# A change to a kernel

A Trainium2 kernel in raw Bass. Each change is traced through the code before it is run; then its result is given, and at the end why.

## The inputs

From the reference program:

~~~python
kernel_name = 'mk_xattn_ffn_d4_seqx_r8_a59b2f'
~~~

The reference program's inputs, by name, type and shape:

~~~text
x: float32 [32, 128, 128]
ctx_1024: float32 [32, 128, 128]
L0_xattn_Wg: float32 [128, 8]
L0_xattn_bg: float32 [8]
L0_xattn_W1: float32 [8, 128, 512]
L0_xattn_b1: float32 [8, 512]
L0_xattn_W2: float32 [8, 512, 128]
L0_xattn_b2: float32 [8, 128]
L0_ffn_centroids: float32 [8, 128]
L0_ffn_routing_bias: float32 [8]
L0_ffn_Wfc_r: float32 [8, 512, 128]
L0_ffn_Wproj_r: float32 [8, 128, 512]
L0_ffn_Wfc_sh: float32 [2, 512, 128]
L0_ffn_Wproj_sh: float32 [2, 128, 512]
L1_xattn_Wq: float32 [128, 128]
L1_xattn_bq: float32 [128]
L1_xattn_Wk: float32 [128, 128]
L1_xattn_bk: float32 [128]
L1_xattn_Wv: float32 [128, 128]
L1_xattn_bv: float32 [128]
L1_xattn_Wo: float32 [128, 128]
L1_xattn_bo: float32 [128]
L1_ffn_gate_w: float32 [8, 128]
L1_ffn_fc1_w: float32 [8, 512, 128]
L1_ffn_fc1_b: float32 [8, 1, 512]
L1_ffn_fc2_w: float32 [8, 512, 128]
L1_ffn_fc2_b: float32 [8, 1, 128]
L2_xattn_w_concat: float32 [128, 128]
L2_ffn_weight: float32 [128, 128]
L2_ffn_bias: float32 [128]
L3_xattn_Wq: float32 [16, 128, 8]
L3_xattn_Wk: float32 [16, 128, 8]
L3_xattn_Wv: float32 [16, 128, 8]
L3_xattn_Wo: float32 [128, 128]
L3_ffn_router_w: float32 [32, 128]
L3_ffn_router_bias: float32 [32]
L3_ffn_gate_w: float32 [32, 128, 128]
L3_ffn_up_w: float32 [32, 128, 128]
L3_ffn_down_w: float32 [32, 128, 128]
L3_ffn_sgate_w: float32 [512, 128]
L3_ffn_sup_w: float32 [512, 128]
L3_ffn_sdown_w: float32 [128, 512]
~~~

## The kernel

This version passes the check below. Parts that the changes do not touch are left out, as marked.

~~~python
from contextlib import ExitStack
import numpy as np
import concourse.bass as bass
from concourse import mybir
F32 = mybir.dt.float32
F32R = mybir.dt.float32r
BF16 = mybir.dt.bfloat16
F16 = mybir.dt.float16
FP8 = mybir.dt.float8e4
U32 = mybir.dt.uint32
I32 = mybir.dt.int32
ALU = mybir.AluOpType
ACT = mybir.ActivationFunctionType
AX = mybir.AxisListType
D = 128
TILES = 32
N = TILES * D
CH = 512
CHUNKS = N // CH
# ... lines 20 to 33 left out
        self.sem, self.base, self.per, self.slots = sem, base, per, slots
        self.credit = per * slots
    def done(self, i):
        return i * self.per + (self.base + self.per * (1 + self.slots))
# ... lines 38 to 41 left out
        self.sem, self.count = sem, 0
# ... lines 43 to 50 left out
    def sb(self, name, shape, dt=F32, ctx=None):
        return (ctx or self.ctx).enter_context(self.nc.sbuf_tensor(name, shape, dt))
    def ps(self, name, ctx, shape=(128, CH), dt=F32):
        return ctx.enter_context(self.nc.psum_tensor(name, list(shape), dt))
    def counter(self, name, items, per=1, slots=2):
        if name not in self.counters:
            self.counters[name] = [self.ctx.enter_context(self.nc.semaphore(f"s_{name}")), 0]
        sem, base = self.counters[name]
        self.counters[name][1] += (items + slots) * per
        return Counter(sem, base, per, slots)
# ... lines 61 to 72 left out
def setup_phase(k, x, ctxT, router_w, router_b, logits, turned_bias):
    nc = k.nc
    with ExitStack() as here:
        stage = k.sb("ctx_stage", [128, 2, CH], F32, here)
# ... lines 77 to 87 left out
        kept = k.counter("kept", CHUNKS)
# ... lines 89 to 94 left out
        def _(sp):
# ... lines 96 to 102 left out
            with sp.Fori(0, PAIRS) as it:
                for u in range(2):
# ... lines 105 to 109 left out
                    sp.dma_start(stage[:, u], ctxT[:, cols(c)]).then_inc(arrived[u].sem, 16)
# ... lines 111 to 116 left out
        def _(pool):
# ... lines 118 to 127 left out
        def _(act):
# ... lines 129 to 132 left out
        def _(dve):
# ... lines 134 to 136 left out
            with dve.Fori(0, PAIRS) as it:
                for u in range(2):
                    c = it * 2 + u
                    dve.wait_ge(arrived[u].sem, arrived[u].done(it))
                    hi, lo = (k.context[:, cols(c, TPC), part, :] for part in range(2))
                    tok = stage[:, u].rearrange("p (t q) -> p t q", q=D)
                    dve.tensor_copy(hi, tok).then_inc(high.sem, 1)
                    dve.wait_ge(high.sem, high.done(c))
                    dve.tensor_tensor(lo, tok, hi.bitcast(F32), ALU.subtract).then_inc(low.sem, 1)
                    dve.wait_ge(scored.sem, scored.done(c))
                    dve.tensor_tensor(
                        logits[:, cols(c, TPC * 8)].rearrange("p (t e) -> p t e", e=8),
                        ps[u][:, :TPC * 8].rearrange("p (t e) -> p t e", e=8),
                        br[:].unsqueeze(1).to_broadcast([128, TPC, 8]), ALU.add).then_inc(kept.sem, 1)
        @block.tensor
        def _(pe):
# ... lines 153 to 159 left out
            with pe.Fori(0, PAIRS) as it:
                for u in range(2):
                    c = it * 2 + u
                    pe.wait_ge(arrived[u].sem, arrived[u].done(it))
                    pe.wait_ge(kept.sem, kept.free(c))
# ... lines 165 to 170 left out
def add_rows(k, dve, got, brought, weighed, c, count):
    for m in range(TPC * count):
# ... lines 173 to 178 left out
        dve.scalar_tensor_tensor(k.X[:, cols(i, D)], got[:, t, cols(j, D)], k.gates[:, j, i:i + 1],
                                 k.X[:, cols(i, D)], ALU.mult, ALU.add).then_inc(weighed.sem, 1)
def norm_phase(k, name, add_y=False, routed=0, add_xn=False, router=None, quant=None, rows=False, columns=True, send=0, top=0, arrives=None, pairs=PAIRS):
# ... lines 182 to 185 left out
    with ExitStack() as here:
# ... lines 187 to 196 left out
        psa = [k.ps(f"{name}_psa{u}", here) for u in range(2)]
# ... lines 198 to 216 left out
        kept = k.counter("kept", chunks_here * bool(router or quant))
# ... lines 218 to 245 left out
        if n_loads or routed:
            @block.sync
            def _(sp):
# ... lines 249 to 267 left out
        def _(act):
# ... lines 269 to 282 left out
            with act.Fori(0, pairs) as it:
# ... lines 284 to 294 left out
                if quant:
                    for u in range(2):
                        c = it * 2 + u
                        act.wait_ge(scored.sem, scored.done(c))
                        act.wait_ge(kept.sem, kept.free(c))
                        act.activation(o16[:, u], psl[u][:], ACT.Copy).then_inc(rounded.sem, 1)
        @block.tensor
        def _(pe):
            for s in (returned, turned, scored):
                pe.nop().then_inc(s.sem, s.credit)
            if turns:
# ... lines 306 to 318 left out
                for i2 in range(pairs // 2):
                    for w in range(2):
# ... lines 321 to 328 left out
                        for u in range(2):
                            c = i2 * 4 + (2 * w + u)
                            if router:
                                pe.wait_ge(taken.sem, taken.done(c))
                                pe.wait_ge(kept.sem, kept.free(c))
# ... lines 334 to 341 left out
        if add_xn:
            @block.gpsimd
            def _(pool):
# ... lines 345 to 351 left out
        if send:
            @block.gpsimd
            def _(pool):
# ... lines 355 to 359 left out
        def _(dve):
# ... lines 361 to 374 left out
            for it in range(pairs):
                chunks = [(u, it * 2 + u) for u in range(2)]
                if add_y:
                    for u, c in chunks:
                        dve.wait_ge(returned.sem, returned.done(c))
                        dve.tensor_tensor(k.X[:, cols(c)], k.X[:, cols(c)], psa[u][:], ALU.add).then_inc(added.sem, 1)
# ... lines 381 to 417 left out
            def split(w):
# ... lines 419 to 431 left out
                if quant:
                    for u, c in chunks:
                        dve.wait_ge(rounded.sem, rounded.done(c))
                        dve.tensor_scalar(k.Y[:, cols(c)], o16[:, u], bq[:], None, ALU.add).then_inc(kept.sem, 1)
                if router:
                    for u, c in chunks:
                        dve.wait_ge(scored.sem, scored.done(c))
                        out = logits[:, cols(c, TPC * E)]
                        if br_dram is None:
                            dve.tensor_copy(out, psl[u][:, :TPC * E]).then_inc(kept.sem, 1)
                        else:
                            dve.tensor_tensor(out.rearrange("p (t e) -> p t e", e=E),
                                                       psl[u][:, :TPC * E].rearrange("p (t e) -> p t e", e=E),
                                                       br[:].unsqueeze(1).to_broadcast([128, TPC, E]), ALU.add) \
                                                           .then_inc(kept.sem, 1)
# ... lines 447 to 469 left out
def route_phase(k, name, E, top, logits, rule, blocks, size=CH, bias=None, cap=None, send=0, blank=False):
# ... lines 471 to 476 left out
    with ExitStack() as here:
# ... lines 478 to 486 left out
        before = k.sb(f"{name}_before", [128, 128], BF16, here)
# ... lines 488 to 515 left out
        curved = k.counter("curved", curves)
# ... lines 517 to 531 left out
        if blank:
            @block.sync
            def _(sp):
# ... lines 535 to 537 left out
        if bias is not None:
            @block.sync
            def _(sp):
# ... lines 541 to 544 left out
        def _(pool):
# ... lines 546 to 571 left out
        def _(act):
            act.nop().then_inc(curved.sem, curved.credit)
            act.wait_ge(shifted.sem, shifted.done(0))
            if rule == "sigmoid":
                act.activation(val[:], logits[:], ACT.Sigmoid)
                act.activation(work[:], eq[:], ACT.Sigmoid).then_inc(curved.sem, 1)
                act.wait_ge(shifted.sem, shifted.done(1))
                act.activation(tops[:], tops[:], ACT.Exp).then_inc(curved.sem, 1)
            elif rule == "logits" or sort:
                act.activation(tops[:], tops[:], ACT.Exp).then_inc(curved.sem, 1)
            else:
                act.activation(val[:], eq[:], ACT.Exp).then_inc(curved.sem, 1)
        @block.tensor
        def _(pe):
# ... lines 586 to 589 left out
            for b in range(banks):
                lo, hi = b * per, min(E, b * per + per)
# ... lines 592 to 602 left out
        def _(dve):
# ... lines 604 to 607 left out
            if rule == "sigmoid":
# ... lines 609 to 611 left out
                dve.wait_ge(curved.sem, curved.done(0))
            elif rule == "softmax" and not sort:
                link(dve, dve.tensor_reduce(red[:], v3(logits[:]), AX.X, ALU.max))
                dve.tensor_tensor(v3(eq[:]), v3(logits[:]), spread(red[:], E), ALU.subtract).then_inc(shifted.sem, 1)
                dve.wait_ge(curved.sem, curved.done(0))
                link(dve, dve.tensor_reduce(red[:], v3(val[:]), AX.X, ALU.add))
                link(dve, dve.reciprocal(red[:], red[:]))
                link(dve, dve.tensor_tensor(v3(work[:]), v3(val[:]), spread(red[:], E), ALU.mult))
            elif not sort:
# ... lines 621 to 634 left out
            for j in range(0 if sort else top):
# ... lines 636 to 638 left out
                link(dve, dve.tensor_tensor(v3(eq[:]), v3(eq[:]), rev[:].unsqueeze(1).to_broadcast([128, TILES, E]),
                                            ALU.mult))
                link(dve, dve.tensor_reduce(red[:], v3(eq[:]), AX.X, ALU.max))
                link(dve, dve.tensor_tensor(v3(picks[:, j]), v3(eq[:]), spread(red[:], E), ALU.is_equal))
                link(dve, dve.tensor_scalar(k.rows[:, :, D + 4 + j], red[:], -1.0, float(E), ALU.mult, ALU.add))
                if j + 1 < top:
                    link(dve, dve.scalar_tensor_tensor(work[:], picks[:, j], -BIG, work[:], ALU.mult, ALU.add))
# ... lines 646 to 653 left out
            if rule == "sigmoid":
                dve.wait_ge(masks_ready.sem, masks_ready.done(0))
                for j in range(top):
                    link(dve, dve.tensor_tensor(eq[:], val[:], picks[:, j], ALU.mult))
                    link(dve, dve.tensor_reduce(tops[:, j], v3(eq[:]), AX.X, ALU.add))
            if rule != "softmax" or sort:
# ... lines 660 to 663 left out
                dve.wait_ge(curved.sem, curved.done(1 if last else 0))
# ... lines 665 to 667 left out
            link(dve, dve.tensor_tensor(k.gates[:, :top], tops[:], red[:].unsqueeze(1).to_broadcast([128, top, TILES]),
                                        ALU.mult))
            dve.wait_ge(counted.sem, counted.done(0))
            for b in range(banks):
                part = slice(b * CH, min(E * L, b * CH + CH))
                n = part.stop - part.start
                link(dve, dve.tensor_tensor_scan(cum[:, part], chain_mask[:, part], ps_all[b][:, :n], 0.0,
                                                 ALU.mult, ALU.add))
# ... lines 676 to 679 left out
            if cap is None:
# ... lines 681 to 684 left out
                link(dve, dve.tensor_tensor_scan(upto[:], ones[:, :E], nblk[:], 0.0, ALU.mult, ALU.add))
                link(dve, dve.tensor_tensor(nblk[:], upto[:], nblk[:], ALU.subtract))
                link(dve, dve.tensor_scalar(first_row[:], nblk[:], float(size), None, ALU.mult))
                link(dve, dve.tensor_tensor(ends[:], first_row[:], total, ALU.add))
            else:
                link(dve, dve.tensor_scalar(ends[:], total, float(cap), None, ALU.min))
                link(dve, dve.tensor_tensor(ends[:], first_row[:], ends[:], ALU.add))
                link(dve, dve.tensor_scalar(nblk[:], first_row[:], 1.0 / size, None, ALU.mult))
# ... lines 693 to 697 left out
            for j in range(top):
                if cap is not None:
                    mine = row[:].rearrange("p (e j t) -> p j t e", j=top, t=TILES)[:, j]
                    link(dve, dve.tensor_tensor(v3(eq[:]), v3(picks[:, j]), valid[:, j], ALU.mult))
# ... lines 702 to 704 left out
                link(dve, dve.tensor_tensor(v3(eq[:]), v3(picks[:, j]), mine, ALU.mult))
                link(dve, dve.tensor_reduce(at[:, j], v3(eq[:]), AX.X, ALU.add))
            if cap is not None:
                link(dve, dve.tensor_tensor(k.gates[:, :top], k.gates[:, :top], ok[:], ALU.mult))
                link(dve, dve.tensor_tensor(at[:], at[:], spare[:], ALU.subtract))
                link(dve, dve.tensor_tensor(at[:], at[:], ok[:], ALU.mult))
# ... lines 711 to 718 left out
            link(dve, dve.tensor_tensor(begun[:], begun[:], ends[:], ALU.mult))
            link(dve, dve.tensor_reduce(tab[:, 1:2], begun[:], AX.X, ALU.add))
            link(dve, dve.scalar_tensor_tensor(tab[:, 1:2], here_b, -float(size), tab[:, 1:2], ALU.mult, ALU.add))
            link(dve, dve.tensor_scalar(diag[:, 0], k.ident[:], tab[:, 0:1], None, ALU.mult))
            dve.tensor_scalar(diag[:, 1], k.ident[:], tab[:, 1:2], None, ALU.mult).then_inc(tabled.sem, 1)
            dve.wait_ge(spread_out.sem, spread_out.done(0))
            link(dve, dve.tensor_copy(k.expert_at[:, :blocks], ps_tab[:, :blocks]))
            link(dve, dve.tensor_scalar(k.expert_of[:, :blocks], ps_tab[:, :blocks], float(E - 1), None, ALU.min))
# ... lines 727 to 730 left out
def moe_phase(k, name, kind, E, top, blocks, w_dram, bias=None, shared=0, fixed=0, sent_before=0, blank=False):
    nc = k.nc
    FT = 4
    WC = 2 * FT * D
    UP = FT * D
    HB = 2 * CH
    B = 256
# ... lines 738 to 745 left out
    with ExitStack() as here:
        raw = k.sb(f"{name}_raw", [128, RAW, WC], F32, here)
        xr = k.select[:, :2 * ROWS_IN * TPB * DW].bitcast(F32).rearrange("p (s t d) -> p s t d", s=ROWS_IN, d=DW)
        xt = k.sb(f"{name}_xt", [128, 2, B], F32, here)
# ... lines 750 to 757 left out
        if shared:
            wh = k.sb(f"{name}_wh", [128, shared, WC], F32R, here)
            wl = k.sb(f"{name}_wl", [128, shared, WC], F32R, here)
# ... lines 761 to 767 left out
            first = k.counter("first_product", 2 * steps)
            acted = k.counter("acted", 2 * steps)
            hsplit = k.counter("h_split", 2 * steps)
            second = k.counter("second_product", steps)
# ... lines 772 to 782 left out
        kept = k.counter("x_kept", blocks, slots=0)
# ... lines 784 to 791 left out
        def _(sp):
            if blank:
                sp.wait_ge(k.b2_turned.sem, k.b2_turned.done(1))
            def fetch_weights(n):
# ... lines 796 to 800 left out
                elif n < shared:
                    sp.wait_ge(low.sem, low.done(n))
                e = n if fixed else sp.value_load(k.expert_of[0:1, n:n + 1], min_val=0, max_val=E - 1)
                sp.dma_start(raw[:, v], w_dram[:, bass.ds(e * WC, WC)]).then_inc(w_in[v].sem, 16)
                if bias:
                    sp.dma_start(b1[:, v], bias[0][:, bass.ds(e * FT, FT)]).then_inc(w_in[v].sem, 16)
                    sp.dma_start(b2[:, v], bias[1][bass.ds(e * D, D)].partition_broadcast(128)) \
# ... lines 808 to 815 left out
            for n in range(shared):
                sp.dma_start(raw[:, n], w_dram[:, (E + n) * WC:(E + n + 1) * WC]).then_inc(s_in.sem, 16)
# ... lines 818 to 836 left out
        def _(pool):
            send_rows(k, pool, k.rows, top, sent.sem, range(sent_before, TILES))
            for b in range(blocks):
                pool.wait_ge(placed.sem, placed.done(b))
                pool.wait_ge(b_out.sem, b_out.done(b))
                for i in range(TPB):
                    n = b * TPB + i
                    pool.indirect_dma_start(k.out_rows[:], bass.IndirectOffsetOnAxis(ap=k.ids[:, n:n + 1], axis=0),
# ... lines 845 to 848 left out
        def _(pe):
            def shared_up(t):
# ... lines 851 to 853 left out
                for p in range(2):
# ... lines 855 to 858 left out
                    last.then_inc(first.sem, 1)
            def shared_down(t):
# ... lines 861 to 863 left out
                for p in range(2):
                    pe.wait_ge(hsplit.sem, hsplit.done(2 * t + p))
                    for f in range(2):
                        m = 2 * p + f
                        w = slice(UP + m * D, UP + m * D + D)
# ... lines 869 to 871 left out
                last.then_inc(second.sem, 1)
            def turn_back(o):
                pe.wait_ge(evac.sem, evac.done(o))
                pe.wait_ge(zout.sem, zout.free(o))
                for i in range(TPC):
                    last = pe.transpose(psz[:, D * i:D * i + D], ys[:, o % 2, D * i:D * i + D], k.ident[:])
                last.then_inc(zturned.sem, 1)
            if shared:
                for s in (first, second, zturned):
# ... lines 881 to 889 left out
            def turn(b):
                pe.wait_ge(x_in[b % ROWS_IN].sem, x_in[b % ROWS_IN].done(b // ROWS_IN))
                if b > 0:
                    pe.wait_ge(kept.sem, kept.done(b - 1))
                for i in range(TPB):
                    last = pe.transpose(pst[:, D * i:D * i + D], xr[:, b % ROWS_IN, i, :D], k.ident[:])
                last.then_inc(turned.sem, 1)
            def up(b):
                n = load_of(b)
                pe.wait_ge(w_in[n % RAW].sem, w_in[n % RAW].done(n // RAW))
                pe.wait_ge(kept.sem, kept.done(b))
                for p in range(2):
                    if b >= 2:
                        pe.wait_ge(b_acted.sem, b_acted.done(2 * (b - 2) + p))
                    elif shared:
                        pe.wait_ge(acted.sem, acted.done(2 * steps - 1))
                    for f in range(2 * p, 2 * p + 2):
                        last = pe.matmul(psu[b % 2][:, f * B:f * B + B], raw[:, n % RAW, f * D:f * D + D],
                                         xt[:, b % 2], start=True, stop=True)
                    last.then_inc(b_first.sem, 1)
            def down(b):
# ... lines 911 to 914 left out
                elif shared:
                    pe.wait_ge(evac.sem, evac.done(CHUNKS - 1))
                for i in range(TPB):
                    for f in range(FT):
                        last = pe.matmul(psy[b % 2][:, D * i:D * i + D], hf[:, b % 2, f * B + D * i:f * B + D * i + D],
                                         raw[:, v, UP + f * D:UP + f * D + D], start=f == 0, stop=f == FT - 1)
                last.then_inc(b_second.sem, 1)
            turn(0)
            up(0)
            turn(1)
            for b in range(blocks):
                if b + 2 < blocks:
                    turn(b + 2)
# ... lines 928 to 931 left out
        def _(act):
            def shared_curve(t):
                for p in range(2):
                    act.wait_ge(first.sem, first.done(2 * t + p))
                    act.wait_ge(hsplit.sem, hsplit.free(2 * t + p))
                    act.wait_ge(second.sem, second.free(t))
# ... lines 938 to 965 left out
        def _(dve):
# ... lines 967 to 972 left out
            def evacuate(o):
                dve.wait_ge(second.sem, second.done((o + 1) * shared - 1))
# ... lines 975 to 996 left out
            def keep_x(b):
# ... lines 998 to 1000 left out
                dve.tensor_copy(xt[:, b % 2], pst[:, :B]).then_inc(kept.sem, 1)
# ... lines 1002 to 1029 left out
def gated_phase(k, name, E, top, w_dram, shared, router, logits, out):
    nc = k.nc
    WC = 3 * D
    UP = 2 * D
    HALF = TILES // 2
    W = HALF * E
    NT = -(-(HALF * D * top // D + E - 1) // 2) * 2
    NP = NT // 2
    FIRST = 8192 // WC
    steps = CHUNKS * shared
    pre = steps // 2
    AHEAD = 2
    XIN, YOUT, GOT = 6, 4, 16
    PARTS = HALF
    with ExitStack() as here:
        wres = k.sb(f"{name}_experts", [128, E * WC], F32, here)
        raw = k.sb(f"{name}_raw", [128, shared, WC], F32, here)
        wh = k.sb(f"{name}_wh", [128, shared, WC], F32R, here)
        wl = k.sb(f"{name}_wl", [128, shared, WC], F32R, here)
        gate = k.sb(f"{name}_gate", [128, 2, CH], F32, here)
        hf = k.sb(f"{name}_hf", [128, 2, CH], F32, here)
        hh = k.sb(f"{name}_hh", [128, 4, CH], F32R, here)
        hl = k.sb(f"{name}_hl", [128, 4, CH], F32R, here)
        ys = k.sb(f"{name}_ys", [128, 2, CH], F32, here)
# ... lines 1054 to 1061 stand in the diff
        eq = k.sb(f"{name}_eq", [128, W], F32, here)
        bits = k.sb(f"{name}_bits", [128, W], BF16, here)
        cum = k.sb(f"{name}_cum", [128, W], F32, here)
        row = k.sb(f"{name}_row", [128, W], F32, here)
        chain_mask = k.sb(f"{name}_chain", [128, W], F32, here)
        best8 = k.sb(f"{name}_best8", [128, HALF, 8], F32, here)
# ... lines 1068 to 1075 left out
        before = k.sb(f"{name}_before", [128, 128], BF16, here)
# ... lines 1077 to 1087 left out
        var = k.sb(f"{name}_var", [128, HALF], F32, here)
        std = k.sb(f"{name}_std", [128, HALF], F32, here)
        rstd = k.sb(f"{name}_rstd", [128, HALF], F32, here)
        xs = ys
        psa = [k.ps(f"{name}_psa{u}", here, (128, 2 * CH)) for u in range(2)]
        psb = [k.ps(f"{name}_psb{u}", here, (128, 2 * CH)) for u in range(2)]
# ... lines 1094 to 1100 stand in the diff
        var_eps = k.counter("var_eps", 1, slots=0)
        rooted = k.counter("rooted", 1, slots=0)
        normed = k.counter("normed", len(late), slots=0)
        n_turned = k.counter("turned", len(late), slots=0)
        taken = k.counter("taken", len(late), slots=0)
        xhigh = k.counter("high", len(late), slots=0)
        xlow = k.counter("low", len(late), slots=0)
        scored = k.counter("scored", len(late), slots=0)
        n_kept = k.counter("kept", len(late), slots=0)
# ... lines 1110 to 1115 left out
        exped = k.counter("curved", 2, slots=0)
# ... lines 1117 to 1125 left out
        first = k.counter("first_product", steps)
# ... lines 1127 to 1130 left out
        second = k.counter("second_product", steps, slots=4)
        evac = k.counter("y_evacuated", CHUNKS)
        zturned = k.counter("y_turned", CHUNKS)
        zout = k.counter("y_kept", CHUNKS, slots=1)
        x_in = [k.counter(f"x_in{v}", 2 * NP // XIN, 16, slots=0) for v in range(XIN)]
        y_out = [k.counter(f"tile_out{v}", 2 * NP // YOUT, 16, slots=0) for v in range(YOUT)]
        turned = k.counter("x_turned", 2 * NT, slots=0)
        kept = k.counter("x_kept", 2 * NT, slots=0)
# ... lines 1139 to 1146 stand in the diff
        weighed = k.counter("row_weighed", 2 * HALF * top, slots=0)
        finished = k.counter("chunk_finished", CHUNKS, slots=0)
        stored = k.counter("chunk_stored", CHUNKS, 16, slots=0)
        block = here.enter_context(nc.Block())
        def v3(ap):
            return ap.rearrange("p (t e) -> p t e", e=E)
        def by_expert(ap):
            return ap.rearrange("p (t e) -> p e t", e=E)
# ... lines 1155 to 1162 stand in the diff
            c, m = divmod(g, TPC * top)
            j, t = divmod(m, TPC)
            return c * TPC + t, j
        @block.sync
        def _(sp):
            sp.dma_start(wr[:], router[0]).then_inc(r_in.sem, 16)
            sp.dma_start(br[:], router[1].partition_broadcast(128)).then_inc(r_in.sem, 16)
            for n in range(shared):
                sp.dma_start(raw[:, n], w_dram[:, (E + n) * WC:(E + n + 1) * WC]).then_inc(w_in.sem, 16)
                sp.wait_ge(w_in.sem, w_in.done(n))
            sp.dma_start(wres[:, :FIRST * WC], w_dram[:, :FIRST * WC]).then_inc(res_in.sem, 16)
            sp.wait_ge(known.sem, known.done(1))
            sp.dma_start(wres[:, FIRST * WC:], w_dram[:, FIRST * WC:E * WC]).then_inc(res_in.sem, 16)
            def fetch(q):
# ... lines 1177 to 1180 left out
                sp.dma_start(xr[:, q % XIN], k.in_rows[q * UP:(q + 1) * UP, :D].rearrange("(t p) d -> p t d", p=D)) \
# ... lines 1182 to 1184 left out
            for q in range(2 * NP):
                if q + XIN < 2 * NP:
                    fetch(q + XIN)
                sp.wait_ge(ykept.sem, ykept.done(2 * q + 1))
                sp.dma_start(k.out_rows[q * UP:(q + 1) * UP].rearrange("(t p) d -> p t d", p=D), yr[:, q % YOUT]) \
# ... lines 1190 to 1195 left out
        def _(pool):
# ... lines 1197 to 1206 left out
            for h in range(2):
                pool.wait_ge(routed.sem, routed.done(h))
                for i in range(h * HALF, h * HALF + HALF):
                    for j in range(top):
                        pool.indirect_dma_start(k.in_rows[:],
                                                bass.IndirectOffsetOnAxis(ap=k.sent_to[:, j, i:i + 1], axis=0),
                                                k.rows[:, i], None).then_inc(sent[h].sem, 16)
            for h in range(2):
                for v in range(YOUT):
                    pool.wait_ge(y_out[v].sem, y_out[v].done(((h + 1) * NP - 1 - v) // YOUT))
                for g in range(h * HALF * top, (h + 1) * HALF * top):
# ... lines 1218 to 1220 left out
                    pool.indirect_dma_start(got[:, g % GOT], None, k.out_rows[:(h + 1) * NT * D],
                                            bass.IndirectOffsetOnAxis(ap=k.sent_to[:, j, i:i + 1], axis=0)) \
                        .then_inc(gathered[g % GOT // 2].sem, 16)
        @block.tensor
        def _(pe):
            for s in (first, second, zturned):
                pe.nop().then_inc(s.sem, s.credit)
            pe.wait_ge(ready.sem, ready.done(0))
            def turn_normal(m):
# ... lines 1230 to 1233 left out
                for t in range(TPC):
                    done = pe.transpose(psn[u][:, D * t:D * t + D], k.rows[:, c * TPC + t, :D], k.ident[:])
# ... lines 1236 to 1258 left out
            def up(t):
# ... lines 1260 to 1266 left out
                done.then_inc(first.sem, 1)
            def down(t):
# ... lines 1269 to 1272 left out
                w = slice(UP, WC)
                mm3(pe, psy[o % 2], wh[:, n, w], wl[:, n, w], hh[:, t % 4], hl[:, t % 4],
                    start=n == 0, stop=n == shared - 1).then_inc(second.sem, 1)
            def turn_back(o):
                pe.wait_ge(evac.sem, evac.done(o))
                pe.wait_ge(zout.sem, zout.free(o))
                for i in range(TPC):
                    done = pe.transpose(psz[:, D * i:D * i + D], ys[:, o % 2, D * i:D * i + D], k.ident[:])
                done.then_inc(zturned.sem, 1)
            def shared_steps(lo, hi):
                for t in range(lo, lo + AHEAD):
                    up(t)
                for t in range(lo, hi):
                    if t + AHEAD < hi:
                        up(t + AHEAD)
                    if t > lo and t % shared == 0:
                        turn_back(t // shared - 1)
                    down(t)
                turn_back(hi // shared - 1)
            expert = {}
            def expert_number(n):
                expert[n] = pe.value_load(k.expert_of[0:1, n:n + 1], min_val=0, max_val=E - 1)
            def one(n, stage):
                if stage == "turn":
                    if n % 2 == 0:
                        pe.wait_ge(x_in[n // 2 % XIN].sem, x_in[n // 2 % XIN].done(n // 2 // XIN))
                    if n >= 2:
                        pe.wait_ge(kept.sem, kept.done(n - 2))
                    pe.transpose(pst[n % 2], xr[:, n // 2 % XIN, n % 2], k.ident[:]).then_inc(turned.sem, 1)
                elif stage == "first":
# ... lines 1303 to 1322 stand in the diff
            pe.wait_ge(hidden.sem, hidden.done(pre - 1))
            pe.wait_ge(evac.sem, evac.done(pre // shared - 1))
            pe.wait_ge(zout.sem, zout.done(pre // shared - 1))
            pe.wait_ge(res_in.sem, res_in.done(1))
            expert_number(0)
# ... lines 1328 to 1334 stand in the diff
        def _(act):
            for s in (gated, hhigh):
                act.nop().then_inc(s.sem, s.credit)
            def gates(h):
                act.wait_ge(shifted.sem, shifted.done(h))
                act.activation(tops[:], tops[:], ACT.Exp).then_inc(exped.sem, 1)
# ... lines 1341 to 1355 left out
            def curve(t):
                act.wait_ge(first.sem, first.done(t))
                act.wait_ge(hidden.sem, hidden.free(t))
                act.activation(gate[:, t % 2], psu[t % 2][:, :CH], ACT.Silu).then_inc(gated.sem, 1)
            def high(t):
                act.wait_ge(hidden.sem, hidden.done(t))
                act.wait_ge(second.sem, second.free(t))
                act.activation(hh[:, t % 4], hf[:, t % 2], ACT.Copy).then_inc(hhigh.sem, 1)
            def shared_steps(lo, hi):
                for t in range(lo, lo + AHEAD):
                    curve(t)
                    if t == lo:
                        high(t)
                for t in range(lo, hi):
                    if t + AHEAD < hi:
                        curve(t + AHEAD)
                    if t + 1 < hi:
                        high(t + 1)
            def one(n, stage):
                if stage == "turn":
                    act.wait_ge(turned.sem, turned.done(n))
                    if n >= 2:
                        act.wait_ge(product.sem, product.done(n - 2))
                    act.activation(xt[:, n % 2], pst[n % 2], ACT.Copy).then_inc(kept.sem, 1)
                elif stage == "first":
                    act.wait_ge(product.sem, product.done(n))
                    if n >= 2:
                        act.wait_ge(rows_done.sem, rows_done.done(n - 2))
                    act.activation(curved[:, n % 2], psg[n % 2][:, :D], ACT.Silu).then_inc(silu.sem, 1)
                elif stage == "second":
# ... lines 1386 to 1388 left out
                    act.activation(yr[:, n // 2 % YOUT, n % 2], psr[n % 2], ACT.Copy).then_inc(ykept.sem, 1)
            shared_steps(0, pre)
            tile_steps(0, NT, one)
            tile_steps(NT, 2 * NT, one)
            shared_steps(pre, steps)
        @block.vector
        def _(dve):
# ... lines 1396 to 1398 left out
            def route(h):
# ... lines 1400 to 1421 left out
                link(dve, dve.tensor_tensor(k.gates[:, :top, tiles], tops[:],
                                            red[:].unsqueeze(1).to_broadcast([128, top, HALF]), ALU.mult))
                dve.wait_ge(counted.sem, counted.done(h))
                link(dve, dve.tensor_tensor_scan(cum[:], chain_mask[:], ps_all, 0.0, ALU.mult, ALU.add))
# ... lines 1426 to 1433 left out
                link(dve, dve.tensor_tensor_scan(upto[:], ones[:, :E], nblk[:], 0.0, ALU.mult, ALU.add))
                link(dve, dve.tensor_tensor(nblk[:], upto[:], nblk[:], ALU.subtract))
                link(dve, dve.tensor_scalar(first_row[:], nblk[:], float(D), float(h * NT * D), ALU.mult, ALU.add))
                link(dve, dve.tensor_tensor(by_e, by_e, spread(first_row[:], HALF), ALU.add))
                for j in range(top):
                    link(dve, dve.tensor_tensor(v3(eq[:]), v3(picks[:, j]), by_e.rearrange("p e l -> p l e"), ALU.mult))
# ... lines 1440 to 1443 left out
                dve.tensor_scalar(diag[:], k.ident[:], tab[:], None, ALU.mult).then_inc(tabled.sem, 1)
                dve.wait_ge(spread_out.sem, spread_out.done(h))
                dve.tensor_scalar(k.expert_of[:, h * NT:(h + 1) * NT], ps_tab[:, :NT], float(E - 1), None, ALU.min) \
# ... lines 1447 to 1457 left out
            def normalise(m):
                for t in range(TPC):
                    i = m * TPC + t
                    done = dve.tensor_scalar(k.rows[:, HALF + i, :D], k.X[:, cols(HALF + i, D)], mv[:, i, 0:1],
                                             rstd[:, i:i + 1], ALU.subtract, ALU.mult)
# ... lines 1463 to 1486 left out
            def hide(t):
                dve.wait_ge(gated.sem, gated.done(t))
                dve.wait_ge(hsplit.sem, hsplit.free(t))
                dve.tensor_tensor(hf[:, t % 2], gate[:, t % 2], psu[t % 2][:, CH:], ALU.mult).then_inc(hidden.sem, 1)
# ... lines 1491 to 1494 left out
            def evacuate(o):
                dve.wait_ge(second.sem, second.done((o + 1) * shared - 1))
# ... lines 1497 to 1501 left out
            def shared_steps(lo, hi, rows=False):
                for t in range(lo, lo + AHEAD):
                    hide(t)
                    if t == lo:
                        split_h(t)
                for t in range(lo, hi):
                    new = t > lo and t % shared == 0
                    if new:
                        evacuate(t // shared - 1)
                    if t + AHEAD < hi:
                        hide(t + AHEAD)
                    if t + 1 < hi:
# ... lines 1514 to 1516 left out
                    if rows and t >= lo + shared:
                        for g in range((t - shared) * TPC * top // shared, (t - shared + 1) * TPC * top // shared):
                            add_row(g)
                evacuate(hi // shared - 1)
                add_shared(hi // shared - 1)
            def add_row(g):
# ... lines 1523 to 1526 left out
                elif g % TPC == 0:
                    dve.wait_ge(zout.sem, zout.done(i // TPC))
                add = dve.scalar_tensor_tensor(k.X[:, cols(i, D)], got[:, g % GOT], k.gates[:, j, i:i + 1],
                                               k.X[:, cols(i, D)], ALU.mult, ALU.add)
                add.then_inc(weighed.sem, 1)
                if g % (TPC * top) == TPC * top - 1:
# ... lines 1533 to 1548 stand in the diff
                        add_row(g)
            shared_steps(0, pre)
            tile_steps(0, NT, one)
            tile_steps(NT, 2 * NT, one)
            for g in range((NT - 8) * 2 // 3, HALF * top):
                add_row(g)
# ... lines 1555 to 1557 left out
def attention_phase(k, name, kind, w_q=None, w_k=None, w_v=None, w_o=None, b_q=None, b_k=None, b_v=None, b_o=None,
# ... lines 1559 to 1566 left out
    with ExitStack() as here:
# ... lines 1568 to 1596 left out
        psr = k.ps(f"{name}_psr", here)
# ... lines 1598 to 1634 left out
        def sweep(eng, chunk_piece, scores, item, after_first=None):
# ... lines 1636 to 1641 left out
            def body(i, first=False, last=False):
                for j in range(BODY):
                    if not (last and j >= BPC):
                        chunk_piece(i, 1 + j // BPC, j % BPC)
                    item(i, j, not (last and j == BODY - 1), not (first and j == 0))
            body(0, first=True)
# ... lines 1648 to 1660 left out
        def _(sp):
# ... lines 1662 to 1671 left out
            with sp.Fori(0, CHUNKS // 2) as i:
                for u in range(2):
# ... lines 1674 to 1683 left out
                    else:
                        for part in range(2):
                            sp.dma_start(mov_rows[:, bass.ds(c * (2 * CH) + part * CH, CH)]
# ... lines 1687 to 1695 left out
                    for half in range(2):
# ... lines 1697 to 1702 left out
                        for piece, part in enumerate((0, 1, 0)):
                            for h in range(4):
                                row = 4 * HD * piece + HD * h
                                tok = bass.ds(c * (2 * CH) + part * CH + 2 * D * half, 2 * D)
                                sp.dma_start(ring[row:row + HD, half, :, h, :].bitcast(F32),
                                             by_head[h][:, :, tok]).then_inc(masked[half].sem, 16)
                        if half == 0:
# ... lines 1710 to 1713 left out
                            for piece, part in enumerate((0, 0, 1)):
                                row = 4 * HD * piece
                                sp.dma_start(stat[row:row + 4 * HD, u].bitcast(F32),
                                             by_group[:, :, bass.ds(c * (2 * CH) + part * CH, CH)]) \
                                    .then_inc(stat_in[u].sem, 16)
        @block.gpsimd
        def _(pool):
# ... lines 1721 to 1776 left out
        def _(pe):
# ... lines 1778 to 1782 left out
            def chunk_piece(i, u, q):
# ... lines 1784 to 1788 left out
                if q == 3:
                    pe.wait_ge(piece_out.sem, piece_out.done(i * 8 + (4 * u + 2)))
                    for t in range(TPC):
                        last = pe.transpose(psm[:, D * t:D * t + D], vtmp[:, D * t:D * t + D], k.ident[:])
# ... lines 1793 to 1813 left out
            def tpose(i, j, g):
# ... lines 1815 to 1817 left out
                for h in range(4):
                    last = pe.transpose(pst[g % 2][:, D * h:D * h + D], expd[:, g, D * h:D * h + D], k.ident[:])
# ... lines 1820 to 1836 left out
            def turn_raw(i, j):
                pe.wait_ge(rawtaken.sem, rawtaken.done(batch(i, j)))
                pe.wait_ge(xadded.sem, xadded.free(batch(i, j)))
                for o in range(2):
                    last = pe.transpose(psr[:, 2 * D + D * o:3 * D + D * o], oraw[:, j % 2, D * o:D * o + D], k.ident[:])
                last.then_inc(rawturned.sem, 1)
            def turn(i, j):
                pe.wait_ge(onorm.sem, onorm.done(batch(i, j)))
                pe.transpose(psr[:, :D], ost[:, j % 2], k.ident[:]).then_inc(oturned.sem, 1)
            def out(i, j):
                pe.wait_ge(otaken.sem, otaken.done(batch(i, j)))
                pe.matmul(psr[:, D:2 * D], ot[:, j % 2], wo[:], start=True, stop=True,
                                    skip_group_check=True).then_inc(oproj.sem, 1)
            def item(i, j, more, behind):
                for g in range(GROUPS):
# ... lines 1852 to 1859 left out
                    if g == 3 and behind:
                        turn(i, j - 1)
# ... lines 1862 to 1864 left out
                if not more:
                    turn_raw(i, j)
                    turn(i, j)
# ... lines 1868 to 1870 left out
        def _(act):
# ... lines 1872 to 1888 left out
            def scores(i, j, g):
# ... lines 1890 to 1894 left out
                elif stable:
# ... lines 1896 to 1910 left out
            def take(i, j):
                act.wait_ge(oturned.sem, oturned.done(batch(i, j)))
                act.wait_ge(oproj.sem, oproj.free(batch(i, j)))
                act.activation(ot[:, j % 2], psr[:, :D], ACT.Copy).then_inc(otaken.sem, 1)
# ... lines 1915 to 1931 left out
        def _(dve):
# ... lines 1933 to 1942 left out
            def chunk_piece(i, u, q):
# ... lines 1944 to 1961 left out
                if stable:
# ... lines 1963 to 1966 left out
                    dve.tensor_scalar(ptmp, psm[:], bias[:, q:q + 1], scale if q == 0 else 1.0,
                                                    ALU.add, ALU.mult).then_inc(piece_out.sem, 1)
                    return
                if q == 0:
                    dve.wait_ge(mov_out.sem, mov_out.free(c))
                    hi, lo, ready = mov[:, 0], mov[:, 1], mov_ready
                else:
                    dve.wait_ge(stat_out.sem, stat_out.free(c))
                    hi, lo, ready = flat[:, 0], flat[:, 1], stat_ready
                m = i * 4 + (2 * u + q)
                dve.tensor_copy(hi, psm[:]).then_inc(tmp_high.sem, 1)
                dve.wait_ge(tmp_high.sem, tmp_high.done(m))
                dve.tensor_tensor(lo, psm[:], hi.bitcast(F32), ALU.subtract).then_inc(ready.sem, 1)
                dve.wait_ge(ready.sem, ready.done(c))
                dve.nop().then_inc(piece_out.sem, 1)
            def front(i, j, g):
                n = group(i, j, g)
                dve.wait_ge(score.sem, score.done(n))
                if stable:
                    dve.wait_ge(curve.sem, curve.free(n))
                    dve.tensor_scalar(rot[:, g % 2], pss[g][:], -1.0, 0.0, ALU.mult, ALU.max).then_inc(shift.sem, 1)
# ... lines 1988 to 1995 left out
            def back(i, j, g):
# ... lines 1997 to 2007 left out
            def normalise(i, j):
# ... lines 2009 to 2015 left out
                dve.tensor_tensor(ost[:, j % 2].rearrange("p (h d) -> p h d", d=HD), o[:, :, :HD],
                                            spread(rs[:, j % 2], HD), ALU.mult).then_inc(onorm.sem, 1)
# ... lines 2018 to 2040 left out
def softmax_phase(k, name, w_q=None, w_k=None, w_v=None, w_o=None, ctx_tok=None):
# ... lines 2042 to 2049 left out
    with ExitStack() as here:
# ... lines 2051 to 2072 left out
        psr = k.ps(f"{name}_psr", here)
# ... lines 2074 to 2140 left out
        def _(sp):
# ... lines 2142 to 2197 left out
        def _(pool):
# ... lines 2199 to 2249 left out
        def _(pe):
# ... lines 2251 to 2320 left out
            def turn(i, j):
                pe.wait_ge(onorm.sem, onorm.done(batch(i, j)))
                pe.transpose(psr[:, :D], ost[:, j % 2], k.ident[:]).then_inc(oturned.sem, 1)
# ... lines 2324 to 2373 left out
        def _(act):
# ... lines 2375 to 2401 left out
            def take(i, j):
                act.wait_ge(oturned.sem, oturned.done(batch(i, j)))
                act.wait_ge(oproj.sem, oproj.free(batch(i, j)))
                act.activation(ot[:, j % 2], psr[:, :D], ACT.Copy).then_inc(otaken.sem, 1)
# ... lines 2406 to 2434 left out
        def _(dve):
# ... lines 2436 to 2459 left out
            def normalise(i, j):
# ... lines 2461 to 2467 left out
                dve.tensor_tensor(ost[:, j % 2].rearrange("p (h d) -> p h d", d=HD), o[:, :, :HD],
                                  spread(rs[:, j % 2], HD), ALU.mult).then_inc(onorm.sem, 1)
# ... lines 2470 to 2501 left out
        k.ident = k.sb("ident", [D, D])
        k.sent_to = k.sb("sent_to", [128, TOP, TILES], U32)
        k.gates = k.sb("gates", [128, TOP, TILES])
        k.expert_of = k.sb("expert_of", [128, 2 * NBLOCKS], I32)
# ... lines 2506 to 2544 left out
def _lay_out(v):
# ... lines 2546 to 2548 left out
    def first(w):
        return w.transpose(1, 0, 2)
    def second(w):
# ... lines 2552 to 2598 left out
~~~

## The check

Each version is built for the chip and then run in the instruction-level simulator with its race detector on. The run must end, and the outputs must be finite and agree with the reference within bounds. A version can fail by a data race, a semaphore race, a deadlock, NaN or inf, wrong values, a read of memory that it has not written, or a refusal by the build. The simulator fills memory that was never written with NaN and refuses most reads of bytes that still belong to an earlier tile. The race detector takes semaphore waits and drains, with what follows from them, as order. Queue order serves between TensorE's matmuls and transposes, except in the row-tile case below; on another engine it does not order a compute instruction's write after an earlier compute instruction's read, whatever the distance. It also counts as data races, when nothing orders them, two engines on one PSUM bank and 32-partition quadrant, reads included; two matmuls from different row tiles of one tiling mode into one bank and quadrant; and two Pool instructions in which different Q7 cores both read or both write the same 16 partitions, the cores being counted from each operand's start partition. A wait on an engine's compute instruction covers its earlier compute instructions. Most reads of SBUF or PSUM bytes last written under another tensor's name are refused, padding included.

## Change 1, to the kernel above

~~~diff
--- before.py
+++ after.py
@@ -1054,8 +1054,7 @@
         xr = k.sb(f"{name}_xr", [128, XIN, 2, D], F32, here)
         xt = k.sb(f"{name}_xt", [128, 2, D], F32, here)
         curved = k.sb(f"{name}_curved", [128, 2, D], F32, here)
-        hrow = k.sb(f"{name}_hrow", [128, 3, D], F32, here)
-        ht = k.sb(f"{name}_ht", [128, 2, D], F32, here)
+        ht = k.sb(f"{name}_ht", [128, 3, D], F32, here)
         yr = k.sb(f"{name}_yr", [128, YOUT, 2, D], F32, here)
         got = k.sb(f"{name}_got", [128, GOT, D], F32, here)
         picks = got[:].rearrange("p s d -> p (s d)").rearrange("p (j w) -> p j w", j=top)
@@ -1094,7 +1093,7 @@
         ps_in, ps_all, ps_tab = psa[0][:, :W], psa[1][:, :W], psb[0][:, :D]
         psu, psy, psz = psa, [b[:, :CH] for b in psb], psb[0][:, CH:]
         pst, psr = [b[:, :D] for b in psb], [b[:, CH:CH + D] for b in psb]
-        psg, psh = [a[:, :UP] for a in psa], [a[:, CH:CH + D] for a in psa]
+        psg = [a[:, :UP] for a in psa]
         psn, psl = [a[:, CH:] for a in psa], [psb[1][:, u * CH:u * CH + TPC * E] for u in range(2)]
         late = range(CHUNKS // 2, CHUNKS)
         r_in = k.counter("loaded", 2, 16, slots=0)
@@ -1139,8 +1138,6 @@
         product = k.counter("tile_first", 2 * NT, slots=0)
         silu = k.counter("tile_curved", 2 * NT, slots=0)
         rows_done = k.counter("tile_hidden", 2 * NT, slots=0)
-        hturned = k.counter("tile_turned", 2 * NT, slots=0)
-        hkept = k.counter("tile_kept", 2 * NT, slots=0)
         last = k.counter("tile_second", 2 * NT, slots=0)
         ykept = k.counter("tile_rows", 2 * NT, slots=0)
         gathered = [k.counter(f"rows_back{v}", 2 * HALF * top // GOT, 32, slots=0) for v in range(GOT // 2)]
@@ -1155,8 +1152,8 @@
         def wide(ap):
             return ap.unsqueeze(1).to_broadcast([128, HALF, E])
         def tile_steps(lo, hi, one):
-            for s in range(lo - 4, hi):
-                for stage, ahead in (("turn", 4), ("first", 3), ("back", 1), ("second", 0)):
+            for s in range(lo - 3, hi):
+                for stage, ahead in (("turn", 3), ("first", 2), ("second", 0)):
                     if lo <= s + ahead < hi:
                         one(s + ahead, stage)
         def place_of(g):
@@ -1303,20 +1300,17 @@
                     pe.wait_ge(kept.sem, kept.done(n))
                     if n >= 2:
                         pe.wait_ge(rows_done.sem, rows_done.done(n - 2))
-                    pe.matmul(psg[n % 2], xt[:, n % 2], wres[:, bass.ds(expert[n] * WC, UP)], start=True, stop=True) \
-                        .then_inc(product.sem, 1)
+                    for f in range(2):
+                        done = pe.matmul(psg[n % 2][:, f * D:f * D + D], wres[:, bass.ds(expert[n] * WC + f * D, D)],
+                                         xt[:, n % 2], start=True, stop=True)
+                    done.then_inc(product.sem, 1)
                     if (n + 1) % NT:
                         expert_number(n + 1)
-                elif stage == "back":
+                else:
                     pe.wait_ge(rows_done.sem, rows_done.done(n))
                     if n >= 2:
-                        pe.wait_ge(hkept.sem, hkept.done(n - 2))
-                    pe.transpose(psh[n % 2], hrow[:, n % 3], k.ident[:]).then_inc(hturned.sem, 1)
-                else:
-                    pe.wait_ge(hkept.sem, hkept.done(n))
-                    if n >= 2:
                         pe.wait_ge(ykept.sem, ykept.done(n - 2))
-                    pe.matmul(psr[n % 2], ht[:, n % 2], wres[:, bass.ds(expert.pop(n) * WC + UP, D)],
+                    pe.matmul(psr[n % 2], ht[:, n % 3], wres[:, bass.ds(expert.pop(n) * WC + UP, D)],
                               start=True, stop=True).then_inc(last.sem, 1)
             pe.wait_ge(known.sem, known.done(1))
             shared_steps(0, pre)
@@ -1328,7 +1322,7 @@
             tile_steps(0, NT, one)
             expert_number(NT)
             tile_steps(NT, 2 * NT, one)
-            for s in (kept, rows_done, hkept, ykept):
+            for s in (kept, rows_done, ykept):
                 pe.wait_ge(s.sem, s.done(2 * NT - 1))
             shared_steps(pre, steps)
         @block.scalar
@@ -1533,16 +1527,11 @@
                     dve.wait_ge(weighed.sem, weighed.done(g))
                     dve.nop().then_inc(finished.sem, 1)
             def one(n, stage):
-                if stage == "back":
-                    dve.wait_ge(hturned.sem, hturned.done(n))
-                    if n >= 2:
-                        dve.wait_ge(last.sem, last.done(n - 2))
-                    dve.tensor_copy(ht[:, n % 2], psh[n % 2]).then_inc(hkept.sem, 1)
-                elif stage == "first":
+                if stage == "first":
                     dve.wait_ge(silu.sem, silu.done(n))
                     if n >= 3:
-                        dve.wait_ge(hturned.sem, hturned.done(n - 3))
-                    dve.tensor_tensor(hrow[:, n % 3], curved[:, n % 2], psg[n % 2][:, D:], ALU.mult) \
+                        dve.wait_ge(last.sem, last.done(n - 3))
+                    dve.tensor_tensor(ht[:, n % 3], curved[:, n % 2], psg[n % 2][:, D:], ALU.mult) \
                         .then_inc(rows_done.sem, 1)
                 elif stage == "second" and n >= NT + 8:
                     for g in range((n - NT - 8) * 2 // 3, (n - NT - 7) * 2 // 3):
~~~

### Trace

1. The diff, hunk by hunk.
- `hrow` (3 slots of D fp32) is removed and `ht` grows from 2 to 3 slots.
- `psh` (second bank of each `psa`) goes; `psg` stays as the first 256 columns.
- Counters `hturned` and `hkept` go.
- `tile_steps` changes from ahead 4/3/1/0 to turn 3, first 2, second 0, starting at lo-3.
- PE "first" becomes two matmuls, weights stationary and `xt` moving, into `psg[n % 2][:, f*D:f*D+D]`, with one `product` increment.
- PE "back" goes; "second" waits `rows_done(n)` and reads `ht[:, n % 3]`.
- The wait list before the second `shared_steps` loses `hkept`.
- DVE "back" goes; DVE "first" writes `ht[:, n % 3]` after `last.done(n - 3)`.

2. Does the algebra still hold? `xr` holds rows [token, feature] and its transpose gives `xt` as [feature, token]. Before, stationary `xt` and moving weights gave [token, 256], then a transpose to [hidden, token]. Now `wres[:, e*WC + f*D ...]` is [feature, hidden], stationary, with `xt` moving, so lhsT.T @ rhs is [hidden, token]. f=0 is columns 0..127, the gate, which ACT reads as `psg[n % 2][:, :D]`. f=1 is columns 128..255, the up half, which DVE reads as `[:, D:]`. The product is the same [hidden, token] array that the old `ht` held. The down matmul, with `ht` stationary and `wres[... + UP, D]` moving, still contracts over hidden and gives [token, D]. The values match.

3. Two groups with `start=True` in one bank: the second matmul clears the written bits of the bank. The Trainium skill's PSUM page says that only bits are cleared, not data. The f=0 group is already complete and nothing accumulates on it later, so columns 0..127 stay intact. Each output is 512 bytes per partition inside one bank.

4. Operand legality. Stationary is [128, 128] fp32 in SBUF, moving is [128, 128] fp32, and the output is fp32 PSUM. The register offset moves from the moving operand to the stationary one. `raw[:, n % RAW, f * D:f * D + D]` in `moe_phase` shows fp32 weights as stationary with a static offset; a dynamic one there is new. fp32 weights are loaded by the matmul itself. Offset arithmetic is `expert[n] * WC + f * D`, the form already used with `+ UP`; the largest end, with `+ UP`, is E*WC, inside `wres`. Nothing printed forbids it; this is left as a small residual about the build.

5. Expert registers. `expert_number(n + 1)` runs after first(n), and second(n) pops. In step s, after first(s+2), the entries are s..s+3, four live; the old lead of 3 held five. first(NT-1) skips the load, because (n+1) % NT is 0, and `expert_number(NT)` follows the first sweep, before first(NT). Each key exists when popped.

6. PSUM reuse of `psg`. For n=0 and 1 the banks were last read by the shared part; PE waits `hidden.done(pre - 1)`, and DVE's hide comes after `gated` from ACT. For n=2, PE waits `rows_done.done(0)`; DVE's multiply of tile 0 waited `silu.done(0)`, so both ACT's read and DVE's read are over. For n=2NT-1 it is the same with 2NT-3. ACT starts only on `product.done(n)`, carried by the second matmul, and a wait on it covers the first one. ACT then DVE reading the same bank are ordered by `silu`.

7. `xt` reuse: ACT turn(n) waits `product.done(n - 2)`, which now covers both reads of `xt[:, n % 2]`. PE first(n) waits `kept.done(n)`. Closed on both sides.

8. `ht` reuse. DVE first(3) writes slot 0 after `last.done(0)`, the completion of the matmul that read slot 0. A middle trip, n=50, writes slot 2 after last(47), slot 2. PE second(n) waits `rows_done.done(n)`. `curved[:, n % 2]` is rewritten by ACT after `rows_done.done(n - 2)`, DVE's reader. Removing `back` removed DVE's wait on last(n-2), which protected only the old two-slot `ht`.

9. Could the shorter pipeline deadlock? In step s, PE runs turn(s+3) needing kept(s+1), first(s+2) needing kept(s+2) and rows_done(s), then second(s) needing rows_done(s) and ykept(s-2).
- kept(s+2) is from ACT's step s-1, whose needs are turned(s+2) from PE step s-1 and product(s) from PE step s-2.
- rows_done(s) is from DVE's step s-2, needing silu(s) from ACT's step s-2 and last(s-3).
- ACT's step s needs turned(s+3), product(s+1), product(s+2), rows_done(s) and last(s).
- DVE first(s+2) needs silu(s+2) and last(s-1).

Every one is produced in an earlier step, or in the same step by a PE instruction ahead of the consumer, with no return dependency. First trip, s=-3: only turn(0). s=-2: turn(1), first(0). s=0: turn(3), first(2) needs rows_done(0), from DVE step -2. Last trip, s=2NT-1: only second. No cycle.

10. Does the input or output stream join a cycle? SP at q stores after `ykept.done(2q + 1)` and fetches q+6 ahead; the fetch's waits, and ACT's before its `yr` write, are left out. Turn now leads second by three tiles instead of four, within twelve tiles of `xr`. DVE's `add_row` in "second" at n >= NT+8 consumes first-half rows, whose stores depend on ykept up to NT-1, PE steps before NT. That stays ahead of it.

11. Tail. `shared_steps(pre, steps)` writes both banks of each `psa` and of `psb[0]`, and the first bank of `psb[1]`. PE waits kept (`pst`), rows_done (`psg`) and ykept (`psr`) at 2NT-1. The dropped `hkept` guarded `psh` alone, which no longer exists. No printed line still names `psh`, `hturned`, `hkept` or `hrow`; unprinted lines cannot be checked.

12. Space shrinks by 2*D*4 = 1024 bytes per partition, and two semaphores fewer may be needed. The race rule for write after read on DVE is met by the `last` wait.

13. Weighing: no fault was found. The riskiest new access is DVE's write of `ht[:, n % 3]` against PE's read three tiles earlier, closed by `dve.wait_ge(last.sem, last.done(n - 3))`. The residual doubt is the register-offset stationary operand at build. The forecast is that the version passes.

Verdict before the run: it passes the check (chance of passing: 90 in 100).

### Result

The version was refused by the build.

~~~text
AssertionError: a register-held lhsT / LDWEIGHTS address is not supported with float32 operands
  line 1221, in gated_phase: @block.tensor
  line 1322, in _: tile_steps(0, NT, one)
  line 1158, in tile_steps: one(s + ahead, stage)
  line 1304, in one: done = pe.matmul(psg[n % 2][:, f * D:f * D + D], wres[:, bass.ds(expert[n] * WC + f * D, D)],
~~~

## Trying a fix

The build refuses a register-held lhsT address with float32 operands, at line 1304 of `gated_phase`. There `wres[:, bass.ds(expert[n] * WC + f * D, D)]` is the stationary operand, `wres` is F32, and `expert[n]` comes from `pe.value_load`. The change swapped the operands of "first"; before it the register offset sat on the moving side, where "second" still has it. Step 4 left this as a doubt. A repair can give the matmul a static stationary address and keep the [hidden, token] result. ACT can copy the chosen 256 columns into `gate[:, n % 2, :UP]`, idle during the tile sweeps, with `xt`'s waits and `kept`. ACT then needs its own expert number and waits on `known` and `res_in`. No other printed matmul has a register-held lhsT.

~~~diff
--- before.py
+++ after.py
@@ -1302,5 +1302,5 @@
                         pe.wait_ge(rows_done.sem, rows_done.done(n - 2))
                     for f in range(2):
-                        done = pe.matmul(psg[n % 2][:, f * D:f * D + D], wres[:, bass.ds(expert[n] * WC + f * D, D)],
+                        done = pe.matmul(psg[n % 2][:, f * D:f * D + D], gate[:, n % 2, f * D:f * D + D],
                                          xt[:, n % 2], start=True, stop=True)
                     done.then_inc(product.sem, 1)
@@ -1371,4 +1371,6 @@
                     if n >= 2:
                         act.wait_ge(product.sem, product.done(n - 2))
+                    e = act.value_load(k.expert_of[0:1, n:n + 1], min_val=0, max_val=E - 1)
+                    act.activation(gate[:, n % 2, :UP], wres[:, bass.ds(e * WC, UP)], ACT.Copy)
                     act.activation(xt[:, n % 2], pst[n % 2], ACT.Copy).then_inc(kept.sem, 1)
                 elif stage == "first":
@@ -1383,4 +1385,6 @@
                     act.activation(yr[:, n // 2 % YOUT, n % 2], psr[n % 2], ACT.Copy).then_inc(ykept.sem, 1)
             shared_steps(0, pre)
+            act.wait_ge(known.sem, known.done(1))
+            act.wait_ge(res_in.sem, res_in.done(1))
             tile_steps(0, NT, one)
             tile_steps(NT, 2 * NT, one)
~~~

Every lhsT of the tile loop is now static. `kept.done(n)` covers the weight copy, and `product.done(n - 2)` frees its slot. ACT's `high(pre - 1)` already waited for DVE's last reads of `gate`, and `first.done(pre)` follows PE's last tile read. No space or semaphore is added. The risks are `value_load` on ACT, its register use over all the tiles, and a left-out use of `gate`; they are small beside the closed orderings. Chance of passing: 83 in 100.

The patched version passed the check.

The run confirms that the build accepts a static float32 lhsT here and that the check finds no fault in the reuse of `gate`; no chip ran it. The patch cures the fault and keeps the change, at the price of one ACT copy and `value_load` per tile. "ACT then needs" is false of the two waits: PE passes both before its first `turned` increment. `gate` being idle was partly a guess at left-out lines.

## Why change 1 failed

The deciding rule is the build's own: float32 data and a register-held address are not accepted together in a stationary operand. It is applied while the instruction is being created, so no wait or value matters. Before the change `xt[:, n % 2]`, at a static address, was stationary in the gate/up product. The down product kept that form, with `ht[:, n % 3]` stationary, and was never at fault.

On a chip. The build refuses this version, so no program exists and nothing reaches a chip.

The trace in hindsight. Step 4 went wrong. It saw that "The register offset moves from the moving operand to the stationary one" and that a dynamic one "there is new", then closed on "Nothing printed forbids it". The absence of a printed rule was taken as permission. Its comparison, `raw[:, n % RAW, f * D:f * D + D]`, is a static address and supports only fp32 stationary data, not a register start. The bounds argument, ending at `E*WC`, did not bear on legality.

The printed code held a hint: both earlier matmuls on `wres` with `bass.ds(expert...)` put it third, as moving operand, in the gate/up product at the cost of a transpose and a copy per tile. Step 4 also noted that the matmul itself loads fp32 weights, but did not ask whether that load accepts a register address. Step 13 named this operand only as residual doubt and ranked the `ht` reuse as the riskiest access. The patched version keeps that reuse and passed.

Step 9's summary is also too narrow: `silu(s+2)`, which DVE's first(s+2) waits for, comes from ACT in the same step, not from a PE instruction. ACT's waits for it are `product(s+2)` and `rows_done(s)`, and its turn(s+3) ahead of it waits only for PE, so the finding of no cycle stands.

To carry over. When a change swaps matmul operands, check dtype and address kind together for the new lhsT: the build refuses a float32 stationary operand whose address is held in a register. A static float32 lhsT, or a register-addressed float32 moving operand, does not show that the combination is accepted.
